# A change to a kernel

A Trainium2 kernel in raw Bass. Each change is traced through the code before it is run; then its result is given, and at the end why.

## The inputs

The reference program's inputs, by name, type and shape:

~~~text
x: float32 [128, 128, 128]
adj: float32 [128, 128, 128]
nodemask: float32 [128, 128]
L0_gnn_W1: float32 [5, 128, 256]
L0_gnn_b1: float32 [5, 256]
L0_gnn_W2: float32 [5, 256, 128]
L0_gnn_b2: float32 [5, 128]
L0_gnn_fusion_w: float32 [5]
L0_ffn_Wg: float32 [8, 128]
L0_ffn_bg: float32 [8]
L0_ffn_W1: float32 [8, 512, 128]
L0_ffn_b1: float32 [8, 512]
L0_ffn_W2: float32 [8, 128, 512]
L0_ffn_b2: float32 [8, 128]
L1_gnn_W: float32 [128, 128]
L1_gnn_b: float32 [128]
L1_ffn_sW1: float32 [128, 128]
L1_ffn_sb1: float32 [128]
L1_ffn_sW2: float32 [128, 128]
L1_ffn_sb2: float32 [128]
L1_ffn_sW3: float32 [128, 128]
L1_ffn_sb3: float32 [128]
L1_ffn_eW1: float32 [4, 128, 128]
L1_ffn_eb1: float32 [4, 128]
L1_ffn_eW2: float32 [4, 128, 64]
L1_ffn_eb2: float32 [4, 64]
L1_ffn_eW3: float32 [4, 64, 128]
L1_ffn_eb3: float32 [4, 128]
L1_ffn_gW: float32 [128, 4]
L1_ffn_gb: float32 [4]
~~~

## The kernel

This version passes the check below. Parts that the changes do not touch are left out, as marked.

~~~python
import numpy as np
import concourse.bass as bass
from concourse import mybir
from contextlib import ExitStack
F32 = mybir.dt.float32
F16 = mybir.dt.float16
F32R = mybir.dt.float32r
I32 = mybir.dt.int32
U16 = mybir.dt.uint16
ALU = mybir.AluOpType
ACT = mybir.ActivationFunctionType
AX = mybir.AxisListType
P = 128
B = 128
N = P
D = P
R = 4
W = R * P
GROUPS = [list(range(25)), [0, 1, 2, 3, 4, 5, 6, 7, 8], [0, 9, 10, 11, 12, 13, 14], [6, 7, 8, 12, 13, 14],
          [3, 4, 5, 9, 10, 11]]
GN = [len(g) for g in GROUPS]
GPT = [P // n for n in GN]
GB = [-(-(-(-B // k)) // R) for k in GPT]
GOFF = [sum(GN[:g]) for g in range(len(GROUPS))]
GR = sum(GN)
NG = max(GN)
NGB = sum(GB)
GHID = 256
E0 = 8
H0 = 512
HC = H0 // P
TILE = 512
NT = (2 * B * N + E0 * (TILE - 1)) // TILE
NTP = NT
# ... lines 35 to 37 left out
NCOL = NTP * R
WW = HC * P + HC * D
# ... lines 40 to 46 stand in the diff
def consts():
    i = np.arange(P)
    ident = np.eye(P, dtype=np.float32)
# ... lines 50 to 54 left out
    before = (i[:, None] < i[None, :]).astype(np.float32)
    b8 = (np.arange(E0)[None, :] < np.arange(E0)[:, None]).astype(np.float32)
    cf = np.concatenate([
# ... lines 58 to 65 stand in the diff
        P * (1.0 - (i[:, None] // E0) % 2).astype(np.float32),
        -((i[:, None] // E0) % 2).astype(np.float32),
# ... lines 68 to 70 left out
        np.broadcast_to(np.arange(P, dtype=np.float32), (P, P)),
        np.broadcast_to(np.arange(NCOL, dtype=np.float32), (P, NCOL)),
    ], axis=1).astype(np.float16)
    selp = np.zeros((2 * R * E1, R, 2, P), np.float32)
    for k in range(R):
# ... lines 76 to 82 stand in the diff
CH_U, CH_1, CH_I, CH_H = 0, P, 2 * P, 3 * P
CH_W = 3 * P + NCOL
def build(nc, x_tok, x_grp, a_grp, w_grp, fus, wg, bg, w_exp, a_t, w_gcn, b_gcn, mask_t,
          w_s, b_s, e_w1, e_w2, e_w3, b_e, b_out, gw, gb, cf_d, ch_d, sel_d, selp_d, out):
    xln_d = nc.dram_tensor("xln_scratch", (B * N, D), F32, kind="Internal").ap()
    y_d = nc.dram_tensor("expert_rows_scratch", (NTP * TILE, D), F32, kind="Internal").ap()
    c_d = [nc.dram_tensor(f"group_rows_scratch{g}", (GB[g] * R * GPT[g] * GN[g], D), F32, kind="Internal").ap()
           for g in range(len(GROUPS))]
    top = ExitStack()
    with top:
        def alloc(ctx, name, shape, dt=F32):
            return ctx.enter_context(nc.sbuf_tensor(name, shape, dt))
        def bank(ctx, name, shape, dt=F32):
            return ctx.enter_context(nc.psum_tensor(name, shape, dt))
        def sem(name):
            return top.enter_context(nc.semaphore(name))
        def pair(name):
            return [sem(name + "_even"), sem(name + "_odd")]
# ... lines 101 to 123 left out
        xtok = alloc(top, "xtok", [P, B, D])
        cf = alloc(top, "cf", [P, CF_W])
        ch = alloc(top, "ch", [P, CH_W], F16)
# ... lines 127 to 161 stand in the diff
        wgt = alloc(early, "wgt", [P, E0])
        bgs = alloc(early, "bgs", [P, E0])
        an = [alloc(early, f"an{p}", [P, 2 * R, N]) for p in range(2)]
# ... lines 165 to 170 stand in the diff
            order = [(0, 0), (1, 0), (2, 0), (3, 0), (4, 0), (0, 1), (0, 2), (1, 1), (0, 3), (2, 1), (0, 4), (3, 1),
                     (4, 1), (0, 5), (1, 2), (0, 6)]
            item = [sum(GB[:g]) + b for g, b in order]
            need = [max(min(t for t, (g, b) in enumerate(order)
                            if g == h and (b + 1) * R * GPT[g] >= min(B, RG * (i + 1)))
# ... lines 176 to 182 stand in the diff
            fw = alloc(ctx, "fw", [P, 5])
            fe = alloc(ctx, "fe", [P, 5])
# ... lines 185 to 196 left out
            yt = alloc(ctx, "yt", [P, W])
            ht = alloc(ctx, "ht", [P, 2, W])
# ... lines 199 to 205 stand in the diff
            tv = [alloc(ctx, f"tv{k}", [P, RG]) for k in range(3)]
            gst = [alloc(ctx, f"gst{p}", [P, RG, 3]) for p in range(2)]
# ... lines 208 to 224 left out
            loaded = pair("g_loaded")
            set_ = sem("g_set")
# ... lines 227 to 240 left out
            y_done = sem("g_y_done")
# ... lines 242 to 244 left out
            h_done = sem("g_h_done")
# ... lines 246 to 248 left out
            o_done = sem("g_o_done")
            os_ready = sem("g_os_ready")
            orl_ready = sem("g_orl_ready")
            rows_stored = pair("g_stored")
            ct_loaded = pair("r_loaded")
            deg_ready = sem("r_deg_ready")
# ... lines 255 to 273 left out
            TURNS = range(NB + 4 + LAG)
            with nc.Block() as block:
                @block.sync
# ... lines 277 to 289 stand in the diff
                            sp.wait_ge(rows_stored[p], 16 * ((t + 2 - p) // 2) + 1)
                        if i >= 2:
                            sp.wait_ge(sel_done, i - 1)
                        for g in range(len(GROUPS)):
                            src = c_d[g][0:B * GN[g], :].rearrange("(b h n) d -> (h n) b d", h=2, n=GN[g])
                            sp.dma_start(ct[i % 2][2 * GOFF[g]:2 * GOFF[g] + 2 * GN[g], :, :],
# ... lines 296 to 302 stand in the diff
                        sp.wait_ge(xl_ready, 2 * i + 2)
                        sp.dma_start(xln_d.rearrange("(b n) d -> n b d", n=N)[:, RG * i:RG * i + RG, :],
                                     xl[i % 2][:, :, :]).then_inc(xln_stored[i % 2], 16)
                    load(0)
                    sp.dma_start(cf[:, CF_ID:CF_ID + P], cf_d[:, CF_ID:CF_ID + P]).then_inc(id_loaded, 16)
                    sp.dma_start(fw[:, :], fus).then_inc(c_loaded, 16)
                    load(1)
                    sp.dma_start(cf[:, CF_ID + P:CF_W], cf_d[:, CF_ID + P:CF_W]).then_inc(rest_loaded, 16)
                    for t in TURNS:
# ... lines 312 to 320 left out
                        if t < NGB:
                            if t >= 2:
                                sp.wait_ge(z_done, t - 1)
                            sp.dma_start(wj[t % 2][:, :], w_grp[item[t]]).then_inc(w_got[t % 2], 16)
# ... lines 325 to 328 left out
                        if 0 <= i + 1 < NB:
                            load_rows(i + 1)
                        if t + 2 < NGB:
# ... lines 332 to 337 stand in the diff
                            sp.dma_start(wgt[:, :], wg).then_inc(rc_loaded, 16)
                            sp.dma_start(bgs[:, :], bg).then_inc(rc_loaded, 16)
                    for p in range(2):
                        sp.wait_ge(xln_stored[p], 8 * NB + 1)
# ... lines 342 to 344 left out
                def _(pool):
                    nc.gpsimd.memset(mhalf[:, :], -0.5).then_inc(half_set, 1)
                    nc.gpsimd.memset(dsum[:, :, :], 0.0).then_inc(deg_ready, 1)
                    pool.wait_ge(half_set, 1)
                    pool.wait_ge(id_loaded, 16)
# ... lines 350 to 358 stand in the diff
                        nc.gpsimd.tensor_tensor(root[j % 2][:, :], pre[j % 2][:, :], mhalf[:, :], ALU.pow)\
# ... lines 360 to 365 left out
                          .then_inc(groot_done, 1)
# ... lines 367 to 375 stand in the diff
                        if 0 <= b - 1 < NB:
# ... lines 377 to 379 left out
                        if t + 1 < NGB:
                            if t + 1 >= 2:
                                pool.wait_ge(xs_ready, t)
# ... lines 383 to 395 stand in the diff
                        act.sem_inc(rows_stored[p], 1)
# ... lines 397 to 399 left out
                    def turned(b, h):
                        act.wait_ge(gt_done, 2 * b + h + 1)
                        nc.scalar.activation(xt[:, h, :], p_gt[h][:, :, :].rearrange("p r d -> p (r d)"), ACT.Copy)\
                          .then_inc(xt_ready, 1)
                    for t in TURNS:
# ... lines 405 to 420 left out
                        if first:
                            act.wait_ge(xsb_ready, t + 1)
                            for k in range(R):
# ... lines 424 to 429 stand in the diff
                            for c in range(2):
                                act.wait_ge(h_done, 2 * t + c - 1)
                                nc.scalar.activation(ht[:, c, :], p_h[c][:, :], ACT.Relu,
                                                     bias=wj[1 - p][:, GHID + 2 * D + c:GHID + 2 * D + c + 1])\
                                  .then_inc(ht_ready, 1)
                        if third:
# ... lines 436 to 443 stand in the diff
                        pe.wait_ge(xl_ready, 2 * b + h + 1)
# ... lines 445 to 449 left out
                    pe.wait_ge(set_, 1)
                    pe.wait_ge(id_loaded, 16)
                    for t in TURNS:
# ... lines 453 to 466 left out
                        if middle:
# ... lines 468 to 473 left out
                            last.then_inc(y_done, 1)
# ... lines 475 to 506 left out
                        if back:
# ... lines 508 to 511 left out
                            last.then_inc(o_done, 1)
                        if third:
                            turn_rows(i - 2, 0)
                        if middle:
                            pe.wait_ge(w_got[q], 16 * ((t - 1) // 2) + 16)
                            pe.wait_ge(yt_ready, t)
                            for c in range(2):
                                nc.tensor.matmul(p_h[c][:, :], wj[q][:, c * P:(c + 1) * P], yt[:, :],
                                                 start=True, stop=True).then_inc(h_done, 1)
# ... lines 521 to 523 left out
                def _(dve):
                    nc.vector.memset(ones[:, :], 1.0).then_inc(set_, 1)
                    dve.sem_inc(os_ready, 1)
                    def fusion():
# ... lines 528 to 530 left out
                        nc.vector.tensor_scalar(fe[:, :], fw[:, :], fm[:, 0:1], None, ALU.subtract).then_inc(fus_s, 1)
# ... lines 532 to 550 left out
                    for t in TURNS:
# ... lines 552 to 558 left out
                        def after(n):
# ... lines 560 to 566 left out
                        if second:
                            if b % (NB // 2) == 0:
                                dve.wait_ge(x_loaded[b // (NB // 2)], 64)
                            dve.wait_ge(sel_done, b + 1)
                            for h in range(2):
                                rows = xtok[0:NG, RG * b:RG * b + RG, :].rearrange("p (b h) d -> p b h d", h=2)[
# ... lines 573 to 575 left out
                        if first:
                            dve.wait_ge(loaded[p], 32 * (t // 2) + 32)
# ... lines 578 to 592 left out
                        if middle:
                            dve.wait_ge(y_done, t)
# ... lines 595 to 600 stand in the diff
                        if search:
# ... lines 602 to 651 left out
                        if search:
# ... lines 653 to 657 left out
                            after(7)
                            step(same(wd[:, :, :], lt, tv[1]))
# ... lines 660 to 665 stand in the diff
                                                                      ALU.mult, ALU.add)
# ... lines 667 to 691 left out
        with ExitStack() as ctx:
# ... lines 693 to 745 left out
            with nc.Block() as block:
                @block.gpsimd
                def _(pool):
                    pool.wait_ge(deg_safe, 1)
# ... lines 750 to 765 stand in the diff
                    zero = ch[:, CH_I:CH_I + 2 * E0].unsqueeze(1).to_broadcast([P, B // 2, 2 * E0])
                    for k in range(2):
                        for h in range(2):
                            last = nc.scalar.activation(mt[:, k, :, 2 * E0 * (1 + h):2 * E0 * (1 + h) + 2 * E0],
                                                        zero, ACT.Copy, scale=0.0)
                    last.then_inc(pad_ready, 1)
                    def distance(m):
                        nc.scalar.activation(gap[m % 2][:, :], ch[:, CH_H:CH_H + NCOL], ACT.Abs,
                                             bias=neg_win[:, m:m + 1]).then_inc(gap_ready, 1)
                    def hot(m):
                        act.wait_ge(gap_ready, m + 1)
                        last = nc.scalar.activation(oh[:, m, :], gap[m % 2][:, :], ACT.Relu, scale=-1.0, bias=1.0)
                        if m + 2 < MB:
                            last.then_inc(gap_used, 1)
                            act.wait_ge(gap_used, m + 1)
                            distance(m + 2)
                    act.wait_ge(win_ready, 1)
                    for m in range(2):
                        distance(m)
                    for m in range(AHEAD):
                        hot(m)
                    for m in range(MB):
                        act.wait_ge(rows_done, m + 1)
                        if m >= 2:
                            act.wait_ge(id_done, m - 1)
                        nc.scalar.activation(rows_[m % 2][:, :], p_rows[m % 2][:, 0:P], ACT.Copy)\
                          .then_inc(rows_ready, 1)
                        if m + AHEAD < MB:
                            hot(m + AHEAD)
                @block.tensor
                def _(pe):
# ... lines 797 to 809 left out
                    half = [slice(h * B // 2, (h + 1) * B // 2) for h in range(2)]
# ... lines 811 to 826 left out
                    for m in range(MB):
                        if m == MB - 1:
                            pe.wait_ge(dis_done, 1)
                            nc.tensor.transpose(p_dis[:, 0:N], dis_g[:, :], ident).then_inc(dis_turned, 1)
# ... lines 831 to 843 left out
                def _(dve):
# ... lines 845 to 849 left out
                    nc.vector.tensor_scalar(deg[:, :], deg[:, :], 1.0, 1e-8, ALU.add, ALU.add).then_inc(deg_safe, 1)
# ... lines 851 to 879 left out
                    nc.vector.tensor_scalar(neg_win[:, :], win_i[:, :], -2.0, cf[:, CF_Q + E0 + 1:CF_Q + E0 + 2],
                                            ALU.mult, ALU.add).then_inc(win_ready, 1)
# ... lines 882 to 923 left out
                    step(nc.vector.tensor_reduce(tex[:, :], tge[:, :, :], AX.X, ALU.add))
                    dve.wait_ge(id_done, MB)
                    step(nc.vector.tensor_copy(idh[:, :], p_id[:, 0:NCOL]))
# ... lines 927 to 932 stand in the diff
            bc = [alloc(ctx, f"bc{p}", [P, EW - WW]) for p in range(2)]
# ... lines 934 to 940 left out
            yo = [alloc(ctx, f"eyo{p}", [P, R, D]) for p in range(2)]
            p_x = bank(ctx, "p_ex", [P, R, D])
            p_h = [bank(ctx, f"p_eh{c}", [P, W]) for c in range(HC)]
            p_y = [bank(ctx, f"p_ey{p}", [P, W]) for p in range(2)]
# ... lines 945 to 952 stand in the diff
            xl_ready = sem("e_xl_ready")
            h_done = sem("e_h_done")
# ... lines 955 to 961 stand in the diff
            yo_ready = sem("e_yo_ready")
            stored = pair("e_stored")
            set_ = sem("e_set")
# ... lines 965 to 977 stand in the diff
                        for k in range(R):
                            pool.indirect_dma_start(
                                out=xg[p][:, k, :], out_offset=None, in_=xln_d,
                                in_offset=bass.IndirectOffsetOnAxis(ap=ids[:, R * j + k:R * j + k + 1], axis=0))\
                                .then_inc(gathered[p], 16)
                    gather(0, 0)
                    gather(1, 1)
                    for j in range(2, NTP):
                        pool.wait_ge(x_done, j - 1)
                        gather(j, j % 2)
                @block.scalar
                def _(act):
                    def evacuate(j, p):
                        act.wait_ge(x_done, j + 1)
                        nc.scalar.activation(xh[p][:, :], p_x[:, :, :].rearrange("p r d -> p (r d)"), ACT.Copy)\
                          .then_inc(xh_ready, 1)
                    def hidden(j, p, c):
                        act.wait_ge(h_done, HC * j + c + 1)
                        act.wait_ge(hl_ready, HC * j + c + 1)
                        nc.scalar.activation(hr[c % 2][:, :], p_h[c][:, :], ACT.Relu, bias=bc[p][:, c:c + 1])\
# ... lines 998 to 1022 stand in the diff
                        pe.wait_ge(gathered[p], half * 16 * R + 16 * R)
# ... lines 1024 to 1026 left out
                    def up(j, p, c):
# ... lines 1028 to 1031 left out
                        nc.tensor.matmul(p_h[c][:, :], wh[p][:, cols1(c)], xl[p][:, :], start=False, stop=True)\
                          .then_inc(h_done, 1)
                    def down(j, p, c):
                        pe.wait_ge(hh_ready, HC * j + c + 1)
                        nc.tensor.matmul(p_y[p][:, :], wh[p][:, cols2(c)], hh[:, c, :], start=c == 0, stop=False)
                        nc.tensor.matmul(p_y[p][:, :], wl[p][:, cols2(c)], hh[:, c, :], start=False, stop=False)
                        pe.wait_ge(hl_ready, HC * j + c + 3)
                        last = nc.tensor.matmul(p_y[p][:, :], wh[p][:, cols2(c)], hl[:, c, :],
                                                start=False, stop=c == HC - 1)
                        if c == HC - 1:
                            last.then_inc(y_done, 1)
                    def transpose_y(j, p):
                        pe.wait_ge(yt_ready, j + 1)
                        if not (isinstance(j, int) and j == 0):
                            pe.wait_ge(yo_ready, j)
                        for k in range(R):
                            last = nc.tensor.transpose(p_yo[:, k, :], yt[p][:, k * P:(k + 1) * P], ident)
                        last.then_inc(yo_done, 1)
# ... lines 1050 to 1056 stand in the diff
                            down(j - 1, q, 2)
                        up(j, p, 1)
                        if before:
                            down(j - 1, q, 3)
# ... lines 1061 to 1067 stand in the diff
                        up(j, p, 3)
                        down(j, p, 1)
# ... lines 1070 to 1076 left out
                @block.vector
                def _(dve):
# ... lines 1079 to 1096 stand in the diff
                                                xh[p][:, :].bitcast(F32), ALU.subtract).then_inc(xl_ready, 1)
                    def h_lo(j, c):
# ... lines 1099 to 1104 stand in the diff
                                                ALU.add).then_inc(yt_ready, 1)
                    def turn(i, p, after, before):
# ... lines 1107 to 1132 stand in the diff
                    dve.wait_ge(set_, 3)
                    nc.vector.tensor_tensor(prob[:, 1, :], dif[:, :], prob[:, 0, :], ALU.mult)
# ... lines 1135 to 1141 stand in the diff
            selp = alloc(ctx, "selp", [2 * R * E1, 2, P], F32R)
            own = alloc(ctx, "own", [2 * R * E1, R])
# ... lines 1144 to 1158 left out
            x4l = alloc(ctx, "x4l", [P, W], F32R)
            w1h = alloc(ctx, "w1h", [P, E1 + 1, P], F32R)
# ... lines 1161 to 1167 stand in the diff
            cws = alloc(ctx, "cws", [P, P // (R * E1), R, E1], F32R)
            cwt = alloc(ctx, "cwt", [KV, P], F32R)
# ... lines 1170 to 1179 left out
            set_ = sem("l_set")
# ... lines 1181 to 1213 left out
            h_done = sem("l_h_done")
# ... lines 1215 to 1218 left out
            stored = pair("l_stored")
            SX = 17
            with nc.Block() as block:
                @block.sync
                def _(sp):
                    def load(j, p):
                        sp.dma_start(at[p][:, :, :], a_t[:, bass.ds(R * j, R), :]).then_inc(a_loaded[p], 16)
                    def body(i, p, complete, norm, aggregate, hidden, finish):
                        j = i + p
                        if complete and aggregate:
                            sp.wait_ge(ag_done, j - 1)
                        if complete:
                            load(j, p)
                        if finish:
                            sp.wait_ge(out_ready, j - 2)
                            sp.dma_start(out.rearrange("b n d -> n b d")[:, bass.ds(R * (j - 4), R), :],
                                         outx[p][:, :, :]).then_inc(stored[p], 16)
                    turns5(sp, NB, body)
                    for p in range(2):
                        sp.wait_ge(stored[p], 8 * NB + 1)
                @block.gpsimd
                def _(pool):
                    def rows(j, p, c, ks):
                        for k in ks:
                            pool.indirect_dma_start(
                                out=yg[p][:, c, k, :], out_offset=None, in_=y_d,
                                in_offset=bass.IndirectOffsetOnAxis(ap=pos_i[:, c, R * j + k:R * j + k + 1], axis=0))\
                                .then_inc(gathered[p], 16)
                    def roots(n, k):
                        pool.wait_ge(pre_ready[k], n)
                        nc.gpsimd.tensor_tensor(root[k][:, :], pre[k][:, :], mhalf[:, 0:R], ALU.pow)\
                          .then_inc(root_done[k], 1)
                    def body(i, p, complete, norm, aggregate, hidden, finish):
                        j = i + p
                        q = 1 - p
                        more = complete and not (isinstance(j, int) and j == NB - 1)
                        if more:
                            if norm:
                                pool.wait_ge(x2_ready, 2 * j)
                            pool.sem_inc(passed, 1)
                            rows(j + 1, q, 0, range(R))
                        if complete:
                            roots(j + 1, 0)
                        early = R // 2 if isinstance(j, int) and j <= 2 else R
                        if more:
                            rows(j + 1, q, 1, range(early))
                        if norm:
                            roots(j, 1)
                        if more:
                            rows(j + 1, q, 1, range(early, R))
                    rows(0, 0, 0, range(R))
                    rows(0, 0, 1, range(R))
                    turns5(pool, NB, body)
                @block.scalar
                def _(act):
                    act.sem_inc(stored[0], 1)
                    act.sem_inc(stored[1], 1)
                    act.wait_ge(set_, 2)
                    def relu(c, u, dst, bias):
                        act.wait_ge(h_done, 8 * c + u + 1)
                        nc.scalar.activation(dst, p_h[u % 2][:, :], ACT.Relu, bias=bias).then_inc(h_ready, 1)
# ... lines 1280 to 1287 left out
                    def body(i, p, complete, norm, aggregate, hidden, finish):
# ... lines 1289 to 1293 left out
                        if hidden:
                            act.wait_ge(t4_done, j - 2)
                            nc.scalar.activation(x4t[:, :], flat(p_tb), ACT.Copy).then_inc(x4t_ready, 1)
                            act.wait_ge(x4t_ready, j - 2)
                            nc.scalar.activation(x4h[:, :], x4t[:, :], ACT.Copy).then_inc(x4h_ready, 1)
                        if aggregate:
                            act.wait_ge(ag_done, j - 1)
                            nc.scalar.activation(agt[:, :], flat(p_ta), ACT.Copy).then_inc(agt_ready, 1)
# ... lines 1302 to 1334 left out
                def _(pe):
# ... lines 1336 to 1340 left out
                    def up(c, e):
                        dst = p_h[e % 2][:, :]
# ... lines 1343 to 1430 left out
                def _(dve):
# ... lines 1432 to 1471 left out
                    def body(i, p, complete, norm, aggregate, hidden, finish):
# ... lines 1473 to 1478 left out
                        def after(n):
# ... lines 1480 to 1637 left out
def layout(x, adj, nodemask, L0_gnn_W1, L0_gnn_b1, L0_gnn_W2, L0_gnn_b2, L0_gnn_fusion_w, L0_ffn_Wg, L0_ffn_bg,
# ... lines 1639 to 1644 left out
    a_grp = np.zeros((NGB, P, R, P), f)
# ... lines 1646 to 1660 left out
    w_exp = np.concatenate([
# ... lines 1662 to 1665 left out
        np.zeros((P, E0, 1), f)], axis=2)
    b_out = np.zeros((KV, R, D), f)
# ... lines 1668 to 1696 left out
~~~

## The check

Each version is built for the chip and then run in the instruction-level simulator with its race detector on. The run must end, and the outputs must be finite and agree with the reference within bounds. A version can fail by a data race, a semaphore race, a deadlock, NaN or inf, wrong values, a read of memory that it has not written, or a refusal by the build. The simulator fills memory that was never written with NaN and refuses most reads of bytes that still belong to an earlier tile. The race detector takes semaphore waits and drains, with what follows from them, as order. Queue order serves between TensorE's matmuls and transposes, except in the row-tile case below; on another engine it does not order a compute instruction's write after an earlier compute instruction's read, whatever the distance. It also counts as data races, when nothing orders them, two engines on one PSUM bank and 32-partition quadrant, reads included; two matmuls from different row tiles of one tiling mode into one bank and quadrant; and two Pool instructions in which different Q7 cores both read or both write the same 16 partitions, the cores being counted from each operand's start partition. A wait on an engine's compute instruction covers its earlier compute instructions. Most reads of SBUF or PSUM bytes last written under another tensor's name are refused, padding included.

## Change 1, to the kernel above

~~~diff
--- before.py
+++ after.py
@@ -40,7 +40,7 @@
 EW = WW + HC + 2
 E1 = 4
 KV = 97
-GA = 4
+GA = 5
 GWID = GHID + 2 * D + 2 + D
 BIG = -3.0e38
 CODE = 1024
@@ -58,8 +58,6 @@
         ident,
         np.broadcast_to(np.arange(E0, 0, -1, dtype=np.float32), (P, E0)),
         np.broadcast_to(b8.reshape(1, -1), (P, E0 * E0)),
-        np.broadcast_to(np.arange(P, dtype=np.float32), (P, P)),
-        i[:, None].astype(np.float32),
         np.broadcast_to(np.arange(NTP, dtype=np.float32), (P, NTP)),
         (i[:, None] + P * i[None, :] + CODE).astype(np.uint16).view(np.float16).astype(np.float32),
         TILE * (i[:, None] % E0 == np.arange(E0)[None, :]).astype(np.float32),
@@ -76,7 +74,7 @@
         for e in range(E1):
             selp[k * E1 + e::R * E1, k, e // 2, (e % 2) * 64:(e % 2) * 64 + 64] = 1
     return cf, ch, sel, selp
-CF_ID, CF_PRI, CF_B8, CF_T, CF_P, CF_J = 0, P, P + E0, P + E0 + E0 * E0, 2 * P + E0 + E0 * E0, 2 * P + E0 + E0 * E0 + 1
+CF_ID, CF_PRI, CF_B8, CF_J = 0, P, P + E0, P + E0 + E0 * E0
 CF_C = CF_J + NTP
 CF_Q = CF_C + B
 CF_W = CF_Q + E0 + 2
@@ -127,35 +125,22 @@
         mhalf = alloc(top, "mhalf", [P, 2 * R])
         ident = cf[:, CF_ID:CF_ID + P]
         pos_i = alloc(top, "pos_i", [P, 2, B], I32)
-        prob = alloc(top, "prob", [P, 2, B])
         dis = alloc(top, "dis", [P, B])
         ids = alloc(top, "ids", [P, NCOL], I32)
-        texp = alloc(top, "texp", [P, NTP], I32)
         tex = alloc(top, "tex", [P, NTP])
         dif = alloc(top, "dif", [P, B])
         x_loaded = [sem("x_loaded_first"), sem("x_loaded_second")]
         half_set = sem("half_set")
         passed = sem("passed")
         wall = alloc(top, "wall", [P, E0, EW])
-        wgcn = alloc(top, "wgcn", [P, D])
-        bgcn = alloc(top, "bgcn", [P, D])
-        maskt = alloc(top, "maskt", [P, B])
-        ws = alloc(top, "ws", [P, 3 * P])
-        bs = alloc(top, "bs", [P, 2])
-        w1 = alloc(top, "w1", [P, E1, P])
-        w2 = alloc(top, "w2", [P, E1, P // 2])
-        w3 = alloc(top, "w3", [P, 2, D])
-        be = alloc(top, "be", [P, E1 + 2])
-        vraw = alloc(top, "vraw", [KV, R, D])
-        gws = alloc(top, "gws", [P, E1])
-        gbs = alloc(top, "gbs", [P, E1])
-        selraw = alloc(top, "selraw", [2 * R * E1, R, 2, P])
+        whi = alloc(top, "whi", [P, E0, WW], F32R)
+        wlo = wall[:, :, 0:WW].bitcast(F32R)
         lc_loaded = sem("l_consts_loaded")
         NC = 13
         lgp = top.enter_context(ExitStack())
-        mask = [alloc(lgp, f"mask{k}", [P, B, E0]) for k in range(2)]
+        mask = [alloc(lgp, f"mask{k}", [P, B, E0], F16) for k in range(2)]
         mb = alloc(lgp, "mb", [P, B, E0], F16)
-        dsum = alloc(lgp, "deg_sums", [P, 2 * R, N])
+        dsum = alloc(lgp, "deg_sums", [P, R, N])
         deg = alloc(lgp, "deg", [P, N])
         early = top.enter_context(ExitStack())
         sel = alloc(early, "sel", [2 * GR, 2 * 32])
@@ -165,6 +150,9 @@
         rc_loaded = sem("r_consts_loaded")
         an_loaded = pair("r_an_loaded")
         w_loaded = sem("w_loaded")
+        whi_ready = sem("w_high_ready")
+        wlo_ready = sem("w_low_ready")
+        W0 = 2
         with ExitStack() as ctx:
             RG = 2 * R
             NB = B // RG
@@ -176,7 +164,6 @@
                         for h in range(len(GROUPS))) for i in range(NB)]
             LAG = 8
             xg = [alloc(ctx, f"xg{p}", [P, R, D]) for p in range(2)]
-            ar = [alloc(ctx, f"ar{p}", [P, R, P]) for p in range(2)]
             ag = [alloc(ctx, f"ag{m}", [P, R, P]) for m in range(GA)]
             wj = [alloc(ctx, f"wj{p}", [P, GWID]) for p in range(2)]
             ones = alloc(ctx, "ones", [P, 1])
@@ -199,7 +186,6 @@
             zs = alloc(ctx, "zs", [P, R, D])
             b2w = [alloc(ctx, f"b2w{p}", [P, D]) for p in range(2)]
             os_ = [alloc(ctx, f"os{p}", [P, R, D]) for p in range(2)]
-            orl = [alloc(ctx, f"orl{p}", [P, R, D]) for p in range(2)]
             ct = [alloc(ctx, f"ct{p}", [2 * GR, R, D]) for p in range(2)]
             lt = alloc(ctx, "lt", [P, RG, E0])
             wd = alloc(ctx, "wd", [P, RG, E0])
@@ -277,13 +263,15 @@
                 def _(sp):
                     def load(j):
                         sp.dma_start(xg[j % 2][:, :, :], x_grp[item[j]]).then_inc(loaded[j % 2], 16)
-                        sp.dma_start(ar[j % 2][:, :, :], a_grp[item[j]]).then_inc(loaded[j % 2], 16)
+                        if j >= GA:
+                            sp.wait_ge(o_done, j - GA + 1)
+                        sp.dma_start(ag[j % GA][:, :, :], a_grp[item[j]]).then_inc(loaded[j % 2], 16)
                     def store(j):
                         g, b = order[j]
                         rows = GPT[g] * GN[g]
                         dst = c_d[g][b * R * rows:(b + 1) * R * rows, :].rearrange("(k r) d -> r k d", r=rows)
                         sp.wait_ge(orl_ready, j + 1)
-                        sp.dma_start(dst, orl[j % 2][0:rows, :, :]).then_inc(rows_stored[j % 2], 16)
+                        sp.dma_start(dst, os_[j % 2][0:rows, :, :]).then_inc(rows_stored[j % 2], 16)
                     def load_rows(i):
                         t = need[i]
                         for p in range(2):
@@ -296,7 +284,7 @@
                                          src[:, R * i:R * i + R, :]).then_inc(ct_loaded[i % 2], 16)
                     def load_adjacency(i):
                         if i >= 2:
-                            sp.wait_ge(deg_ready, i)
+                            sp.wait_ge(deg_ready, 2 * i - 1)
                         sp.dma_start(an[i % 2][:, :, :], a_t.rearrange("m b n -> b m n")[:, RG * i:RG * i + RG, :])\
                           .then_inc(an_loaded[i % 2], 16)
                     def store_normalised(i):
@@ -332,6 +320,8 @@
                             sp.wait_ge(xs_ready, t + 1)
                             sp.wait_ge(ag_ready, t + 1)
                             load(t + 2)
+                        if W0 <= t < W0 + E0:
+                            sp.dma_start(wall[:, t - W0, :], w_exp[:, t - W0, :]).then_inc(w_loaded, 16)
                         if t == 1:
                             sp.dma_start(ch[:, :], ch_d).then_inc(ch_loaded, 16)
                             sp.dma_start(sel[:, :], sel_d).then_inc(rc_loaded, 16)
@@ -350,9 +340,7 @@
                     plus = ident.unsqueeze(1).to_broadcast([P, R, P])
                     def add(j):
                         pool.wait_ge(loaded[j % 2], 32 * (j // 2) + 32)
-                        if j >= GA:
-                            pool.wait_ge(o_done, j - GA + 1)
-                        nc.gpsimd.tensor_tensor(ag[j % GA][:, :, :], ar[j % 2][:, :, :], plus, ALU.add)\
+                        nc.gpsimd.tensor_tensor(ag[j % GA][:, :, :], ag[j % GA][:, :, :], plus, ALU.add)\
                           .then_inc(ag_ready, 1)
                     def group_roots(j):
                         pool.wait_ge(pre_ready, j + 1)
@@ -367,9 +355,10 @@
                     def degrees(b):
                         pool.wait_ge(gnb_ready, b + 1)
                         pool.wait_ge(an_loaded[b % 2], 16 * (b // 2) + 16)
-                        pool.wait_ge(deg_ready, b + 1)
-                        nc.gpsimd.tensor_tensor(dsum[:, :, :], dsum[:, :, :], an[b % 2][:, :, :], ALU.add)\
-                          .then_inc(deg_ready, 1)
+                        for h in range(2):
+                            pool.wait_ge(deg_ready, 2 * b + h + 1)
+                            nc.gpsimd.tensor_tensor(dsum[:, :, :], dsum[:, :, :], an[b % 2][:, h * R:h * R + R, :],
+                                                    ALU.add).then_inc(deg_ready, 1)
                     add(0)
                     for t in TURNS:
                         b = t - LAG - 1
@@ -383,13 +372,12 @@
                             add(t + 1)
                         if 0 <= b < NB:
                             roots(b)
-                    for k, m in ((1, 4), (2, 2)):
-                        pool.wait_ge(deg_ready, NB + k)
-                        nc.gpsimd.tensor_tensor(dsum[:, 0:m, :], dsum[:, 0:m, :], dsum[:, m:2 * m, :], ALU.add)\
-                          .then_inc(deg_ready, 1)
-                    pool.wait_ge(deg_ready, NB + 3)
+                    pool.wait_ge(deg_ready, 2 * NB + 1)
+                    nc.gpsimd.tensor_tensor(dsum[:, 0:2, :], dsum[:, 0:2, :], dsum[:, 2:4, :], ALU.add)\
+                      .then_inc(deg_ready, 1)
+                    pool.wait_ge(deg_ready, 2 * NB + 2)
                     nc.gpsimd.tensor_tensor(deg[:, :], dsum[:, 0, :], dsum[:, 1, :], ALU.add).then_inc(deg_ready, 1)
-                    pool.wait_ge(deg_ready, NB + 4)
+                    pool.wait_ge(deg_ready, 2 * NB + 3)
                 @block.scalar
                 def _(act):
                     for p in range(2):
@@ -424,6 +412,10 @@
                                 last = nc.scalar.activation(xs[p][:, k, :], xg[p][:, k, :], ACT.Identity,
                                                             scale=dsc[p][:, k:k + 1], bias=xsb[p][:, k:k + 1])
                             last.then_inc(xs_ready, 1)
+                        if W0 < t <= W0 + E0:
+                            e = t - W0 - 1
+                            act.wait_ge(w_loaded, 16 * e + 16)
+                            nc.scalar.activation(whi[:, e, :], wall[:, e, 0:WW], ACT.Copy).then_inc(whi_ready, 1)
                         if third:
                             turned(b, 0)
                         if middle:
@@ -436,8 +428,7 @@
                             turned(b, 1)
                         if back:
                             act.wait_ge(os_ready, t)
-                            act.wait_ge(rows_stored[p], 16 * (t // 2) - 15)
-                            nc.scalar.activation(orl[p][:, :, :], os_[p][:, :, :], ACT.Relu).then_inc(orl_ready, 1)
+                            nc.scalar.activation(os_[p][:, :, :], os_[p][:, :, :], ACT.Relu).then_inc(orl_ready, 1)
                 @block.tensor
                 def _(pe):
                     def turn_rows(b, h):
@@ -595,6 +586,11 @@
                             nc.vector.tensor_tensor(ys[:, :, :], p_y[:, :, :],
                                                     dinv[(t - 1) % GA][:, :].unsqueeze(2).to_broadcast([P, R, D]),
                                                     ALU.mult).then_inc(ys_ready, 1)
+                        if W0 + 1 < t <= W0 + 1 + E0:
+                            e = t - W0 - 2
+                            dve.wait_ge(whi_ready, e + 1)
+                            nc.vector.tensor_tensor(wlo[:, e, :], wall[:, e, 0:WW], whi[:, e, :].bitcast(F32),
+                                                    ALU.subtract).then_inc(wlo_ready, 1)
                         if second:
                             dve.wait_ge(x1_ready, b + 1)
                             stats((0,))
@@ -660,6 +656,7 @@
                         if back:
                             dve.wait_ge(o_done, t - 1)
                             dve.wait_ge(b2_s, t - 1)
+                            dve.wait_ge(rows_stored[p], 16 * (t // 2) - 15)
                             for k in range(R):
                                 last = nc.vector.scalar_tensor_tensor(os_[p][:, k, :], p_z[:, k, :],
                                                                       wdi[p][:, k:k + 1], b2w[p][:, :],
@@ -750,16 +747,6 @@
                     nc.gpsimd.tensor_tensor(dis_g[:, :], deg[:, :], mhalf[:, 0:1].to_broadcast([P, N]), ALU.pow)\
                       .then_inc(dis_done, 1)
                     pool.wait_ge(dis_done, 1)
-                @block.sync
-                def _(sp):
-                    sp.dma_start(wall[:, :, :], w_exp).then_inc(w_loaded, 16)
-                    for dst, src in ((wgcn[:, :], w_gcn), (bgcn[:, :], b_gcn), (maskt[:, :], mask_t),
-                                     (ws[:, :], w_s), (bs[:, :], b_s), (w1[:, :, :], e_w1), (w2[:, :, :], e_w2),
-                                     (w3[:, :, :], e_w3), (be[:, :], b_e), (vraw[:, :, :], b_out),
-                                     (gws[:, :], gw), (gbs[:, :], gb), (selraw[:, :, :, :], selp_d)):
-                        sp.dma_start(dst, src).then_inc(lc_loaded, 16)
-                    sp.wait_ge(w_loaded, 16)
-                    sp.wait_ge(lc_loaded, 16 * NC)
                 @block.scalar
                 def _(act):
                     nc.scalar.activation(dif[:, :], dif[:, :], ACT.Exp).then_inc(exp_done, 1)
@@ -927,6 +914,21 @@
                     step(nc.vector.tensor_scalar(ids[:, :], idh[:, :].bitcast(U16), float(-CODE), 0.0,
                                                  ALU.add, ALU.max))
         lgp.close()
+        prob = alloc(top, "prob", [P, 2, B])
+        texp = alloc(top, "texp", [P, NTP], I32)
+        wgcn = alloc(top, "wgcn", [P, D])
+        bgcn = alloc(top, "bgcn", [P, D])
+        maskt = alloc(top, "maskt", [P, B])
+        ws = alloc(top, "ws", [P, 3 * P])
+        bs = alloc(top, "bs", [P, 2])
+        w1 = alloc(top, "w1", [P, E1, P])
+        w2 = alloc(top, "w2", [P, E1, P // 2])
+        w3 = alloc(top, "w3", [P, 2, D])
+        be = alloc(top, "be", [P, E1 + 2])
+        vraw = alloc(top, "vraw", [KV, R, D])
+        gws = alloc(top, "gws", [P, E1])
+        gbs = alloc(top, "gbs", [P, E1])
+        selraw = alloc(top, "selraw", [2 * R * E1, R, 2, P])
         with ExitStack() as ctx:
             wh = [alloc(ctx, f"wh{p}", [P, WW], F32R) for p in range(2)]
             wl = [alloc(ctx, f"wl{p}", [P, WW], F32R) for p in range(2)]
@@ -945,8 +947,9 @@
             p_yo = bank(ctx, "p_eyo", [P, R, D])
             cols1 = lambda c: slice(c * P, (c + 1) * P)
             cols2 = lambda c: slice(H0 + c * D, H0 + (c + 1) * D)
-            w1_ready = sem("e_w1_ready")
-            w2_ready = sem("e_w2_ready")
+            bc_ready = sem("e_bias_ready")
+            w1_copied = pair("e_w1_copied")
+            w2_copied = pair("e_w2_copied")
             gathered = pair("e_gathered")
             x_done = sem("e_x_done")
             xh_ready = sem("e_xh_ready")
@@ -955,7 +958,6 @@
             hr_ready = sem("e_hr_ready")
             hh_ready = sem("e_hh_ready")
             hl_ready = sem("e_hl_ready")
-            wh_ready = sem("e_wh_ready")
             y_done = sem("e_y_done")
             yt_ready = sem("e_yt_ready")
             yo_done = sem("e_yo_done")
@@ -965,13 +967,41 @@
             with nc.Block() as block:
                 @block.sync
                 def _(sp):
-                    dst = y_d.rearrange("(t p) d -> p t d", p=P)
+                    rows = y_d.rearrange("(t p) d -> p t d", p=P)
+                    def l_constants():
+                        for dst, src in ((wgcn[:, :], w_gcn), (bgcn[:, :], b_gcn), (maskt[:, :], mask_t),
+                                         (ws[:, :], w_s), (bs[:, :], b_s), (w1[:, :, :], e_w1), (w2[:, :, :], e_w2),
+                                         (w3[:, :, :], e_w3), (be[:, :], b_e), (vraw[:, :, :], b_out),
+                                         (gws[:, :], gw), (gbs[:, :], gb), (selraw[:, :, :, :], selp_d)):
+                            sp.dma_start(dst, src).then_inc(lc_loaded, 16)
+                    def weights(j, e, half, copied):
+                        cols = slice(half * H0, (half + 1) * H0)
+                        for dst, src in ((wh, whi), (wl, wlo)):
+                            sp.dma_start(dst[j % 2][:, cols].bitcast(F32),
+                                         src[:, bass.ds(e, 1), cols].rearrange("p a w -> p (a w)").bitcast(F32))\
+                              .then_inc(copied[j % 2], 16)
+                    def of_tile(j):
+                        return sp.value_load(texp[0:1, bass.ds(j, 1)], min_val=0, max_val=E0 - 1)
+                    sp.wait_ge(set_, 1)
+                    for j in range(2):
+                        e = of_tile(j)
+                        weights(j, e, 0, w1_copied)
+                        weights(j, e, 1, w2_copied)
                     for j in range(NTP):
                         p = j % 2
+                        if j + 2 < NTP:
+                            e = of_tile(j + 2)
+                            sp.wait_ge(h_done, HC * j + HC)
+                            weights(j + 2, e, 0, w1_copied)
+                            sp.wait_ge(y_done, j + 1)
+                            weights(j + 2, e, 1, w2_copied)
                         sp.wait_ge(yo_ready, j + 1)
-                        sp.dma_start(dst[:, j * R:j * R + R, :], yo[p][:, :, :]).then_inc(stored[p], 16)
+                        sp.dma_start(rows[:, j * R:j * R + R, :], yo[p][:, :, :]).then_inc(stored[p], 16)
+                        if j == 1:
+                            l_constants()
                     for p in range(2):
                         sp.wait_ge(stored[p], 16 * ((NTP + 1 - p) // 2) + 1)
+                    sp.wait_ge(lc_loaded, 16 * NC)
                 @block.gpsimd
                 def _(pool):
                     def gather(j, p):
@@ -998,25 +1028,18 @@
                           .then_inc(hr_ready, 1)
                         act.wait_ge(hr_ready, HC * j + c + 1)
                         nc.scalar.activation(hh[:, c, :], hr[c % 2][:, :], ACT.Copy).then_inc(hh_ready, 1)
-                    def turned(j, i, p):
-                        act.wait_ge(yo_done, j + 1)
-                        act.wait_ge(stored[p], 8 * i + 1)
-                        nc.scalar.activation(yo[p][:, :, :], p_yo[:, :, :], ACT.Copy).then_inc(yo_ready, 1)
-                    def turn(i, p, after, before):
+                    def turn(i, p, after):
                         j = i + p
                         hidden(j, p, 0)
                         hidden(j, p, 1)
                         if after:
                             evacuate(j + 1, 1 - p)
                         hidden(j, p, 2)
-                        if before:
-                            turned(j - 1, i if p else i - 2, 1 - p)
                         hidden(j, p, 3)
                     evacuate(0, 0)
                     for j in range(NTP):
-                        turn(j - j % 2, j % 2, j < NTP - 1, j >= 1)
-                    last = NTP - 1
-                    turned(last, last - last % 2, last % 2)
+                        act.wait_ge(bc_ready, j + 1)
+                        turn(j - j % 2, j % 2, j < NTP - 1)
                 @block.tensor
                 def _(pe):
                     def transpose_x(j, p, half):
@@ -1050,7 +1073,7 @@
                     def turn(i, p, after, before):
                         j = i + p
                         q = 1 - p
-                        pe.wait_ge(w1_ready, j + 1)
+                        pe.wait_ge(w1_copied[p], 32 * (j // 2) + 32)
                         pe.wait_ge(xh_ready, j + 1)
                         up(j, p, 0)
                         if before:
@@ -1061,7 +1084,7 @@
                         if after:
                             transpose_x(j + 1, q, (j + 1) // 2)
                         up(j, p, 2)
-                        pe.wait_ge(w2_ready, j + 1)
+                        pe.wait_ge(w2_copied[p], 32 * (j // 2) + 32)
                         down(j, p, 0)
                         if before:
                             transpose_y(j - 1, q)
@@ -1079,18 +1102,11 @@
                     dve.sem_inc(stored[0], 1)
                     dve.sem_inc(stored[1], 1)
                     dve.sem_inc(hl_ready, 2)
-                    def take(j, p, w, half, ready):
-                        cols = slice(half * H0, (half + 1) * H0)
-                        nc.vector.tensor_copy(wh[p][:, cols], w[:, cols]).then_inc(wh_ready, 1)
-                        dve.wait_ge(wh_ready, 2 * j + half + 1)
-                        nc.vector.tensor_tensor(wl[p][:, cols], w[:, cols], wh[p][:, cols].bitcast(F32),
-                                                ALU.subtract).then_inc(ready, 1)
                     def of_tile(j):
-                        e = dve.value_load(texp[0:1, bass.ds(j, 1)], min_val=0, max_val=E0 - 1)
-                        return wall[:, bass.ds(e, 1), :].rearrange("p a w -> p (a w)")
-                    def take_1(j, p, w):
-                        nc.vector.tensor_copy(bc[p][:, :], w[:, WW:EW])
-                        take(j, p, w, 0, w1_ready)
+                        return dve.value_load(texp[0:1, bass.ds(j, 1)], min_val=0, max_val=E0 - 1)
+                    def biases(p, e):
+                        nc.vector.tensor_copy(bc[p][:, :], wall[:, bass.ds(e, 1), WW:EW]
+                                              .rearrange("p a w -> p (a w)")).then_inc(bc_ready, 1)
                     def x_lo(j, p):
                         dve.wait_ge(xh_ready, j + 1)
                         nc.vector.tensor_tensor(xl[p][:, :], p_x[:, :, :].rearrange("p r d -> p (r d)"),
@@ -1099,6 +1115,10 @@
                         dve.wait_ge(hh_ready, HC * j + c + 1)
                         nc.vector.tensor_tensor(hl[:, c, :], hr[c % 2][:, :], hh[:, c, :].bitcast(F32), ALU.subtract)\
                           .then_inc(hl_ready, 1)
+                    def turned(j, i, p):
+                        dve.wait_ge(yo_done, j + 1)
+                        dve.wait_ge(stored[p], 8 * i + 1)
+                        nc.vector.tensor_copy(yo[p][:, :, :], p_yo[:, :, :]).then_inc(yo_ready, 1)
                     def rows(j, p):
                         dve.wait_ge(y_done, j + 1)
                         nc.vector.tensor_scalar(yt[p][:, :], p_y[p][:, :], bc[p][:, HC:HC + 1], None,
@@ -1107,26 +1127,24 @@
                         j = i + p
                         q = 1 - p
                         if after and before:
-                            w = of_tile(j + 1)
+                            e = of_tile(j + 1)
                         h_lo(j, 0)
                         if before:
                             rows(j - 1, q)
                         if after and before:
                             dve.wait_ge(yt_ready, j)
-                            take_1(j + 1, q, w)
+                            biases(q, e)
                         h_lo(j, 1)
                         if after:
                             x_lo(j + 1, q)
                         h_lo(j, 2)
-                        if after and before:
-                            take(j + 1, q, w, 1, w2_ready)
+                        if before:
+                            turned(j - 1, i if p else i - 2, q)
                         h_lo(j, 3)
                     nc.vector.tensor_scalar(texp[:, :], tex[:, :], float(E0 - 1), None, ALU.min).then_inc(set_, 1)
                     dve.wait_ge(set_, 1)
                     for t in range(2):
-                        w = of_tile(t)
-                        take_1(t, t, w)
-                        take(t, t, w, 1, w2_ready)
+                        biases(t, of_tile(t))
                     nc.vector.tensor_scalar(prob[:, 1, :], dif[:, :], 1.0, None, ALU.add).then_inc(set_, 1)
                     dve.wait_ge(set_, 2)
                     nc.vector.reciprocal(prob[:, 0, :], prob[:, 1, :]).then_inc(set_, 1)
@@ -1135,7 +1153,9 @@
                     x_lo(0, 0)
                     for j in range(NTP):
                         turn(j - j % 2, j % 2, j < NTP - 1, j >= 1)
-                    rows(NTP - 1, (NTP - 1) % 2)
+                    last = NTP - 1
+                    rows(last, last % 2)
+                    turned(last, last - last % 2, last % 2)
         with ExitStack() as ctx:
             NB = B // R
             vout = alloc(ctx, "vout", [KV, R, D], F32R)
@@ -1161,7 +1181,7 @@
             w1l = alloc(ctx, "w1l", [P, E1 + 1, P], F32R)
             gr = alloc(ctx, "gr", [P, R, D])
             hs = [alloc(ctx, f"hs{k}", [P, W]) for k in range(2)]
-            he = [alloc(ctx, f"he{e}", [P, W]) for e in range(E1)]
+            he = [whi[:, e, 0:W].bitcast(F32) for e in range(E1)]
             rp = [alloc(ctx, f"rp{k}", [P, W]) for k in range(2)]
             rc = [alloc(ctx, f"rc{k}", [P, W]) for k in range(2)]
             cw = alloc(ctx, "cw", [P, R, E1])
~~~

### Trace

1. Hunks in order.
   - GA goes from 4 to 5.
   - `cf` loses two column blocks, with offsets to match.
   - Allocations: `whi` is new, `wlo` is a view of `wall`, `mask` becomes F16, `dsum` is halved, and the late constants move after `lgp.close()`.
   - New semaphores `whi_ready`, `wlo_ready`, and W0 = 2. `ar` and `orl` go away.
   - SP loads into `ag`, stores from `os_`, waits on a new `deg_ready` count, and loads `wall` one expert per turn.
   - Pool adds in place and sums degrees in halves.
   - ACT makes `whi` and applies Relu in place. DVE makes `wlo` and waits on `rows_stored`.
   - The routing-phase SP block is removed.
   - Expert phase: SP copies weights by DMA, `turned` moves from ACT to DVE, biases get `bc_ready`.
   - `he` becomes views of `whi`.

2. Do the `cf` offsets agree? The removed blocks are 128 columns and 1 column. They stood after the `b8` block, which ends at P + E0 + 64. The new CF_J is exactly that, and CF_C, CF_Q and CF_W derive from it. They agree.

3. `ag` in place. `load(j)` waits `o_done >= j - GA + 1` for j >= 5. For j = 5, issued in turn 3, the wait is 1, so group 0 has finished its last use of slot 0. For j = 15 the wait is 11, which is group 10, the same slot. Pool's `add(j)` waits 32 per round on `loaded[j % 2]`. Round j+2 is issued only after `ag_ready >= j + 1`, so one round per parity is in flight. A stall would need `o_done` of group t-3 to depend on load(t+2), and it does not.

4. `deg_ready`. The memset gives 1. For b = 0 the halves wait 1 and 2; for b = 15 they wait 31 and 32, leaving 33 = 2*NB + 1. The tail waits 33, 34, 35. `load_adjacency(2)` waits 3, both halves of batch 0. Batch 3 waits 5, both halves of batch 1. The counts close.

5. `os_` in place. ACT waits `os_ready >= t`, writes, and raises `orl_ready`; SP stores after it. DVE in turn 4 waits `rows_stored[0] >= 17`, which is the ACT's initial 1 plus the store of group 0. The DVE write therefore follows both ACT's write and the store's read.

6. `wall`. SP issues expert e in turn 2 + e with `.then_inc(w_loaded, 16)`. ACT in turn 3 + e waits `16 * e + 16`. Can expert e+1 be in flight at that wait? The Trainium skill's DMA page warns that two DMAs in flight on one semaphore can satisfy the earlier count with the later one's engines. SP in turn T issues expert T-2 after `xs_ready >= T + 1`, which ACT raises in turn T before its `whi` step of that turn. That wait covers ACT's turn T-1 only, so expert T-4. Expert T-3, issued the turn before, is not closed by it.

7. Other waits of SP in turn T. `z_done >= T - 1` rests on `ht` of group T-2, made by ACT in turn T-1, so it is too early as well. A `store(T - 2)` before the `wall` DMA would close it: it waits `orl_ready >= T - 1`, which ACT raises at the end of turn T, after its wait for expert T-3. The call of `store` lies in lines left out (312 to 320 or 325 to 328). W0 = 2 is the first turn in which group 0 reaches ACT's `back`, which fits such a store, but the position is not visible. This stays open and is the main risk.

8. `whi` and `wlo`. ACT reads `wall[:, e, 0:WW]` and raises `whi_ready`. DVE waits e+1 and writes `wlo` over the same addresses, element for element. ACT's read is finished by then. The view belongs to the tensor `wall`, so the name is kept. The last turns are 10 for ACT and 11 for DVE, inside 28 turns. The bias columns WW to EW are not overwritten.

9. Weight copies. For j = 0 and 1 SP waits `set_ >= 1`, so `texp` is written. Each half is two DMAs of 16 on a parity semaphore, and PE waits `32 * (j // 2) + 32`. The next round on that parity comes after `h_done >= 4j + 4` or `y_done >= j + 1`, both behind PE's own wait for the earlier round. No two rounds mix. Both sides are bitcast to F32, so no cast is asked of the SP queue; the values were already written as F32R by ACT and DVE.

10. Deadlock across SP, PE and DVE? In SP's trip j, `y_done >= j + 1` comes in PE's turn j+1 after `up(j + 1, 1)`, which needs w1 of tile j+1, issued in trip j-1. `yo_ready >= j + 1` needs `transpose_y(j)`, behind w2 of tile j+1, also issued in trip j-1. DVE's `turned(j - 1)` stands after `h_lo(j, 2)`; PE's transpose stands before `up(j, 3)` and of `hl_ready` needs only `>= 4j + 3`, which the initial 2 plus `h_lo(j, 0)` gives. For the last tile, `rows` then `turned` run after the loop. There is no cycle in the printed lines.

11. `bc`. The first two `biases` raise 2, and turn j >= 1 raises j + 2; ACT in turn j waits j + 1. The overwrite of `bc[q]` follows `yt_ready >= j`, whose chain through `y_done` covers ACT's `hidden(j - 1, 3)`. DVE's later read in `rows` follows PE, which follows ACT, which waited `bc_ready`.

12. Late constants. Thirteen DMAs match NC = 13, and SP waits for all of them before the block ends. `prob` and `texp` get their first printed writes in the expert phase. `he` takes 512 of 1024 columns of `whi` after the block that last read them. The uses of the F16 `mask` are left out and cannot be judged. The SBUF total cannot be formed from the printed lines.

13. Weighing. The counts, slot reuse and the new engine order hold wherever printed. The riskiest new access is ACT's read of `wall` behind the single `w_loaded`. If the hidden store of group t-2 does not precede it, a semaphore race follows. The matching start W0 = 2 and the usual stage numbering make the ordered case somewhat likelier. The line that would close it is `sp.wait_ge(orl_ready, j + 1)` inside `store`. The forecast is a narrow pass, with a semaphore race as the nearest failure.

Verdict before the run: it passes the check (chance of passing: 54 in 100).

### Result

The version failed with a semaphore race.

~~~text
SemaphoreRace: SP (I-91) increments semaphore 108:w_loaded from 16 to 32 and is not ordered after Activation (I-676)'s wait for it >= 16, which can be met by SP (I-81) (incremented it to 16) and also by this update: on hardware the wait may pass after either.
~~~

## Trying a fix

Steps 6 and 7 found this fault: I-81 is SP's DMA of expert 0, I-91 that of expert 1, I-676 ACT's wait for 16 on `w_loaded`. A repair must order each increment after that wait or after the 16 it counts; waiting on SP needs no further semaphore.

~~~diff
--- before.py
+++ after.py
@@ -322,4 +322,6 @@
                             load(t + 2)
                         if W0 <= t < W0 + E0:
+                            if t > W0:
+                                sp.wait_ge(w_loaded, 16 * (t - W0))
                             sp.dma_start(wall[:, t - W0, :], w_exp[:, t - W0, :]).then_inc(w_loaded, 16)
                         if t == 1:
~~~

Before expert e is loaded, SP waits for `16 * e`, so all increments of the experts before it have landed and no later one can help meet ACT's count. The wait depends only on DMAs already issued, so it adds no deadlock, space or semaphore. The main risk is a second fault that the race hid, in the later expert phase, the F16 `mask` uses or the reused `whi`; most printed counts there close. Chance of passing: 73 in 100.

The patched version passed the check.

The pass confirms the cause; the patched version was not run on a chip. The patch cures the fault and gives up having two `wall` loads in flight. "A repair must order each increment" is too strong: two semaphores by parity would also serve. Expert e + 2, issued behind `xs_ready >= e + 5`, follows ACT's turn e + 3 wait for expert e, so that keeps the overlap.

## Why change 1 failed

An increment that a wait for at least a count did not count is safe when ordered after the wait, or after the increments that the wait counted. The check applies this, and the Trainium skill's DMA page gives the hardware reason: the engines of a DMA finish independently, so a later load can fill an earlier count. Before the change one DMA filled `wall`, so no second load could do so. A chip could copy part of `wall` before it lands; not run.

The trace in hindsight. Steps 6 and 7 reached the fault, cited the DMA warning and found that `xs_ready` leaves the previous turn's load open. Step 13 then leaned to a pass on a supposed place for the call of `store`, supported only by W0 = 2 fitting it and by "the usual stage numbering". Step 7 itself set `z_done` aside as too early. The printed lines gave no order between the increment and the wait, so a semaphore race was the likelier verdict; the result shows that the left-out lines do not give that order either.

Step 6 also says that the wait `xs_ready >= T + 1` covers "ACT's turn T-1 only"; it covers ACT up to that increment in turn T, still short of that turn's wait on `w_loaded`, so expert T-4 stands.

Step 9 applied the right test to the weight copies, where `w1_copied` and `w2_copied` are paired by parity and each new round follows PE's wait for the earlier one. The same test on `w_loaded` finds no such order in the printed lines. The patched version supplies it from the other side: each load follows the landing of the one before.

To carry over. When one bulk load becomes a stream of DMAs that step a single semaphore, check that each issue is ordered after the consumer's wait for the previous count, or after the increments which that wait counts; where a printed wait falls one step short and no other printed line gives the order, expect a race rather than suppose that a left-out line closes it.
